# A change to a kernel

A Trainium2 kernel in raw Bass. Each change is traced through the code before it is run; then its result is given, and at the end why.

## The inputs

From the reference program:

~~~python
kernel_name = 'mk_macaron_d1_jaxref_r4_a535d3'
~~~

The reference program's inputs, by name, type and shape:

~~~text
L0_attn_x: float32 [1, 4096, 256]
L0_attn_WQ: float32 [16, 16, 256]
L0_attn_WK: float32 [16, 16, 256]
L0_attn_WV: float32 [16, 16, 256]
L0_attn_WO: float32 [16, 256, 16]
L0_ffn_W_exp: float32 [256, 1024]
L0_ffn_b_exp: float32 [1024]
L0_ffn_up_weights: float32 [10, 512, 2, 2]
L0_ffn_up_bias: float32 [1024]
L0_ffn_down_weights: float32 [10, 512, 2, 2]
L0_ffn_W_con: float32 [1024, 256]
L0_ffn_b_con: float32 [256]
L0_ffn_down_bias: float32 [256]
~~~

## The kernel

This version passes the check below. Parts that the changes do not touch are left out, as marked.

~~~python
import concourse.bass as bass
from concourse import mybir
from contextlib import ExitStack
f32 = mybir.dt.float32
f32r = mybir.dt.float32r
i32 = mybir.dt.int32
bf16 = mybir.dt.bfloat16
ALU = mybir.AluOpType
ACT = mybir.ActivationFunctionType
AX = mybir.AxisListType
S, D, H, DH = 4096, 256, 16, 16
HID, STAGES = 1024, 10
P = 128
TILE = 512
NT = S // TILE
NB = S // P
BT = TILE // P
DK = D // P
HB = HID // P
INNER = 7
DV = DH + 1
PARTS = 2
# ... lines 23 to 25 left out
SC = GROUPS * DH
# ... lines 27 to 29 left out
ORDER = [5, 4, 3, 2, 1, 0, 6, 7]
# ... lines 31 to 33 left out
LAST = {j: max(n for n, (a, _) in enumerate(CH) if a == j) for j in range(NT)}
# ... lines 35 to 37 left out
NU = len(UNITS)
UNIT_N = H * NU
GROUP = 3
GROUP_N = UNIT_N // GROUP + 1
VALUES_BEHIND = 3
FINAL_BEHIND = 3
S_BANKS = 3
P_BUFFERS = 8
C_BUFFERS = 6
FOLD_WIDTHS = (256,)
# ... lines 48 to 53 stand in the diff
H_AHEAD = 7
MX0_FIRST = (BT - 1) * BT
LAST_LEFT = len(MX0[NT - 2]) - 4
SLICE = 2 * 16
# ... lines 58 to 65 left out
def place(j):
    return (j + 2) % NT
W_LEN = w_offset(INNER)
MU_ORDER = (0, 2, 1, 3)
# ... lines 70 to 76 stand in the diff
        X = sb("X", [P, NB, D])
        OA = sb("OA", [P, NB, D])
        V = sb("V", [P, NB, H, DV])
        KT = sb("KT", [P, S])
        QT = sb("QT", [P, S])
        PG = sb("PG", [P, HB, TILE])
        PB = [PG[:, i, :] for i in range(P_BUFFERS)]
        VH = sb("VH", [P, NB, DV])
        MU, MUL = sb("MU", [P, DK, HID]), sb("MUL", [P, DK, HID])
        MD = sb("MD", [P, HB, D])
        WQ, WK, WO = (sb(n, [P, DK, D]) for n in ("WQ", "WK", "WO"))
        XN = sb("XN", [P, BT, D])
        XTH, XTL = (sb(n, [P, DK, TILE]) for n in ("XTH", "XTL"))
        X2 = sb("X2", [P, PARTS, DK, TILE])
        X2H, X2L = X2[:, 0, :, :], X2[:, 1, :, :]
        W2 = sb("W2", [P, PARTS, 3, DK, D])
        WH, WL = W2[:, 0, :, :, :], W2[:, 1, :, :, :]
        G = PG
        SP3 = [OA[:, 16 + 4 * i:20 + 4 * i, :].rearrange("p a b -> p (a b)")
               .rearrange("p (k t) -> p k t", k=PARTS) for i in range(4)]
        XN2A = OA[:, 0:BT, :]
        OS3 = sb("OS3", [P, O_BUFFERS, P])
        OS = [OS3[:, i, :] for i in range(O_BUFFERS)]
        MASK = sb("MASK", [P, TILE + 3 * P], bf16)
# ... lines 101 to 107 left out
        OB = sb("OB", [P, D])
        OB2 = OS3[:, 0:D // P, :].rearrange("p a b -> p (a b)")
        BNS = sb("BNS", [P, NB, 6])
        LN = sb("LN", [P, 4, NB])
        MEAN = sb("MEAN", [P, NB])
        RSTD = sb("RSTD", [P, NB])
        MXP = sb("MXP", [P, NB, NT])
        NEGM = sb("NEGM", [P, NB // 2])
        MP = sb("MP", [P, 2, PARTS, NB // 2])
        MT = [sb(f"MT{i}", [P, Q32]) for i in range(2)]
        PS = ctx.enter_context(nc.psum_tensor("PS", [P, 8 * 512], f32))
# ... lines 119 to 122 left out
        def y_bank(b, y=None):
            return bank((4 if y == Y_W0 else 6) + b % 2, D)
# ... lines 125 to 127 left out
            TURNS += h[:H_AHEAD] + ([("qk", (t - 1) * 4 + w) for w in range(4)] if t else []) + h[H_AHEAD:]
        def turn_bank(kind, i):
            return 2 + TURNS.index((kind, i)) % 2
        def before_in_bank(kind, i):
# ... lines 132 to 139 stand in the diff
        g_ = G[:, :, :].rearrange("p a b -> p (a b)")
        def wide(i):
# ... lines 142 to 147 stand in the diff
        FOLD_A = 2 * HB * (D + 1)
        FU, FD = fold_scratch(oa), fold_scratch(vv)
        V_TAIL = NB * H * DV - DK * D
        WV = vv[:, V_TAIL:V_TAIL + DK * D].rearrange("p (k d) -> p k d", k=DK)
        BW = D + 1
        WE = g_[:, 0:HB * BW].rearrange("p (b d) -> p b d", b=HB)
        WC = MD
# ... lines 155 to 157 left out
        AT = oa[:, FOLD_A:FOLD_A + HID]
        def wc_block(b):
            return WC[:, b, :]
        o_parts = nc.dram_tensor("o_parts", [H, Q32, S], f32).ap()
        scratch = {n: nc.dram_tensor(f"{n}_parts", [PARTS, H * DH, S], f32).ap() for n in "qk"}
        const_rdy, dve_seq, pool_seq = sem("const_rdy"), sem("dve_seq"), sem("pool_seq")
        in_up, in_down = ([sem(f"{n}{s}") for s in range(INNER)] for n in ("in_up", "in_down"))
        in_we, in_wc, in_d, in_proj, in_bias = (
            sem(n) for n in ("in_we", "in_wc", "in_d", "in_proj", "in_bias"))
        x_in = [sem(f"x_in{t}") for t in range(NT)]
        a_up, a_down = sem("a_up"), sem("a_down")
        fold_ps, mix_a, mix_v, mu_ps, mu_ev, mu_low, xt_high = (
            sem(n) for n in ("fold_ps", "mix_a", "mix_v", "mu_ps", "mu_ev", "mu_low", "xt_high"))
        at_ps, at_ev, md_ps, md_ev, gb_rdy, ob_rdy = (
            sem(n) for n in ("at_ps", "at_ev", "md_ps", "md_ev", "gb_rdy", "ob_rdy"))
        bns_done, ln_step, var_rdy, std_rdy = sem("bns_done"), sem("ln_step"), sem("var_rdy"), sem("std_rdy")
        xn_rdy, tr_ps, xt_rdy, xb_rdy = sem("xn_rdy"), sem("tr_ps"), sem("xt_rdy"), sem("xb_rdy")
        ot_rdy, x2_half = sem("ot_rdy"), sem("x2_half")
        w_high, w_low, x2_high, x2_rdy = sem("w_high"), sem("w_low"), sem("x2_high"), sem("x2_rdy")
        os_out = [sem(f"os_out{i}") for i in range(O_BUFFERS)]
        ld_o = [sem(f"ld_o{i}") for i in range(2)]
        h_ps, gelu_done, y_ps, y_ev = sem("h_ps"), sem("gelu_done"), sem("y_ps"), sem("y_ev")
        qk_ps, hi_done, parts_done = (
            sem(n) for n in ("qk_ps", "hi_done", "parts_done"))
        parts_out = [sem(f"parts_out{i}") for i in range(4)]
        v_ps, v_ev = sem("v_ps"), sem("v_ev")
        att_init = sem("att_init")
        ld_ck, ld_cq, ld_nk, ld_nq = ([sem(f"ld_{n}{t}") for t in range(NT)] for n in ("ck", "cq", "nk", "nq"))
        m_ld = [sem("m_ld0"), sem("m_ld1")]
        m_ld_n = [sem("m_ld_n0"), sem("m_ld_n1")]
        st_ps, exp_done, masked, pv_done = sem("st_ps"), sem("exp_done"), sem("masked"), sem("pv_done")
        mx_copied, fold_step, mx_folded = sem("mx_copied"), sem("fold_step"), sem("mx_folded")
        vh_rdy = [sem(f"vh_rdy{t}") for t in range(NT)]
# ... lines 191 to 196 stand in the diff
            return 2 * t - 1 if t else 0
        def seq_p(t):
            return 2 * t + 2 if t < NT - 1 else 2 * NT - 1
        def seq_f2(k):
# ... lines 201 to 208 left out
        def mx0_beside(t):
            late = [(t - 2, i) for i in range(MX0_FIRST, len(MX0[t - 2]))] if t >= 2 else []
            soon = [(t - 1, i) for i in range(min(MX0_FIRST, len(MX0[t - 1])))] if 1 <= t < NT else []
            if t == NT - 1:
                soon = soon[:LAST_LEFT]
            if t == NT:
                late = [(NT - 2, i) for i in range(LAST_LEFT, len(MX0[NT - 2]))]
            return [late[i:i + 2] for i in range(0, len(late), 2)], soon
        def pair(late, place):
            k = ("h5", "qk", "h7", "v").index(place)
            return late[k] if k < len(late) else []
        def beside_y(late, soon, t, b):
            left = [item for p in late[3 if t == NT - 1 else 4:] for item in p] if t < NT else []
            return (left[BT:] + soon)[BT * (b - 1):BT * b] if b else left[0:BT]
        x_v = x.rearrange("(t b p) d -> t p b d", p=P, b=BT)
        def tile_blocks(t):
            return slice(t * BT, (t + 1) * BT)
        def block_at(t, b):
            return slice(t * BT + b, t * BT + b + 1)
# ... lines 228 to 241 left out
        def mix_steps(down):
            order = (9, 8, 7) if down else (7, 8, 9)
            wt = DD if down else DU
            for k, s in enumerate(order):
# ... lines 246 to 251 left out
        def mix_src(down, k, b):
            if k == 0:
                return wc_block(b) if down else bank(b, BW)
            w = D if down else BW
            return (T0, T1)[k % 2][:, b, 0:w]
        def mix_dst(down, k, b):
            w = D if down else BW
            return (T1, T0)[k % 2][:, b, 0:w]
        O_SUM = bank(O_BANK, P)
# ... lines 261 to 270 left out
        VALUES_IN, first = [], 0
        for g in range(GROUP_N):
            last = min(GROUP * (g + 1) - VALUES_BEHIND, UNIT_N) if g < GROUP_N - 1 else UNIT_N
            stop = next((u + 1 for u in range(first, last) if ends_tile(u)), last)
            VALUES_IN.append(range(first, stop))
            first = stop
        def tile_ended(n):
            h, n = divmod(n, NCH)
            return [(h, j) for j in range(NT) if 0 <= h < H and LAST[j] == n]
# ... lines 280 to 288 left out
        COPY_N = {u: n for n, u in enumerate(u for u in range(MX_UNITS) if copied(u))}
# ... lines 290 to 294 left out
        def split_items(i):
            h, grp = divmod(i, 2)
            first, last = (LAST[ORDER[FIRST_ROWS - 1]] + 1) * BT if grp else 0, NU if grp else (
                LAST[ORDER[FIRST_ROWS - 1]] + 1) * BT
            return [h * NU + m - MX_AHEAD for m in range(first, last) if h * NU + m >= MX_AHEAD]
        def split_group(i):
            return split_items(i)[-1] // GROUP + 1
        def splits_in(g):
            return [(i, k) for i in range(1, 2 * H) for k in range(4) if split_group(i) + k // GROUP == g]
# ... lines 304 to 319 left out
        def _(sp):
# ... lines 321 to 332 left out
            for b, d in ((b_con, OB[:, :]), (down_b, OB2)):
                sp.dma_start(d, b.rearrange("(o d) -> o d", o=1).to_broadcast([P, D])).then_inc(in_bias, 16)
            for d, w in ((WQ, wq), (WK, wk), (WV, wv), (WO, wo)):
                sp.dma_start(d[:, :, :], w.rearrange("(k p) n -> p k n", p=P)).then_inc(in_proj, 16)
            def load_k(kt, h, c, sig):
                ts, hs = slice(c * TILE, (c + 1) * TILE), slice(h * DH, (h + 1) * DH)
                sp.dma_start(kt[0:2 * DH, ts], scratch["k"][0:2, hs, ts]).then_inc(sig, 16)
                sp.dma_start(kt[2 * DH:3 * DH, ts], scratch["k"][0:1, hs, ts]).then_inc(sig, 16)
            def load_q(qt, h, j, sig):
                ts, hs = slice(j * TILE, (j + 1) * TILE), slice(h * DH, (h + 1) * DH)
                to = slice(place(j) * TILE, (place(j) + 1) * TILE)
                sp.dma_start(qt[0:2 * DH, to], scratch["q"][0:1, hs, ts].to_broadcast([2, DH, TILE])).then_inc(sig, 16)
                sp.dma_start(qt[2 * DH:3 * DH, to], scratch["q"][1:2, hs, ts]).then_inc(sig, 16)
            def load_m(i):
                g = i % 2
                sp.wait_ge(mt_ev, i + 1)
                half = NB // 2
                c0 = (1 - g) * (S // 2)
                for to, sig in ((CQ, m_ld[g]), (NQ, m_ld_n[g])) if i >= 2 * (H - 1) else ((CQ, m_ld[g]),):
# ... lines 352 to 354 left out
            def store_sums(h, j):
                q = h * NT + RANK[j]
                sp.wait_ge(os_ev, q + 1)
                sp.dma_start(o_parts[h, :, j * TILE:(j + 1) * TILE].rearrange("v (b t) -> b v t", b=BT),
                             OS[q % O_BUFFERS][:, :]).then_inc(os_out[q % O_BUFFERS], 16)
            def load_sums(k):
                j = tile_at(k)
                q = (H - 1) * NT + k
# ... lines 363 to 365 left out
                ts = slice(j * TILE, (j + 1) * TILE)
                for i in range(DK):
                    hs = slice(i * P // DH, (i + 1) * P // DH)
                    sp.dma_start(OT[k % 2][:, i, :], o_parts[hs, 0:DH, ts]).then_inc(ld_o[k % 2], 16)
                    sp.dma_start(SUMS[k % 2][:, i, :], o_parts[hs, DH:DV, ts].to_broadcast([P // DH, DH, TILE])
                                 ).then_inc(ld_o[k % 2], 16)
            def store_part(t, w):
                part = PART_AT[w]
                sp.wait_ge(parts_done, t * 4 + w + 1 + FREE_QK)
                dst = scratch["q" if part < 2 else "k"][:, (part % 2) * P:(part % 2 + 1) * P, t * TILE:(t + 1) * TILE]
# ... lines 376 to 395 left out
            for s in range(-AHEAD, H * NCH + 3):
                for i in range(1, 2 * H):
# ... lines 398 to 400 left out
                j, c = CH[n] if h < H - 1 else (0, 1)
# ... lines 402 to 409 left out
                j, c = CH[n] if 0 <= h < H - 1 else (0, 1)
# ... lines 411 to 419 left out
                for h, j in tile_ended(s - 3):
                    if h == H - 1 and RANK[j] < 2:
# ... lines 422 to 430 left out
            for g in range(2):
                sp.wait_ge(m_ld[g], 16 * BT * H)
                sp.wait_ge(m_ld_n[g], 16 * BT)
        @block.gpsimd
        def _(pool):
# ... lines 436 to 444 left out
            nc.gpsimd.affine_select(out=MASK[:, :], in_=MASK[:, :], compare_op=ALU.is_ge, fill=-1e30, base=3 * P,
                                    pattern=[[-1, TILE + 3 * P]], channel_multiplier=1).then_inc(const_rdy, 1)
# ... lines 447 to 452 left out
            inner_product(nc.gpsimd, FD, link, in_down)
            pool.sem_inc(a_down, 1)
            def add_bias(t, n):
                pool.wait_ge(xn_rdy, n + 1)
# ... lines 457 to 464 stand in the diff
                    pool.sem_inc(passed[0], 1)
                nc.gpsimd.tensor_copy(VH[:, c * BT:(c + 1) * BT, :],
                                      V[:, c * BT:(c + 1) * BT, h, :]).then_inc(vh_rdy[c], 1)
# ... lines 468 to 475 left out
            def fold(u):
# ... lines 477 to 480 left out
                for k, w in enumerate(FOLD_WIDTHS):
                    done = steps + 3 * k
                    d = c[:, w:2 * w]
                    nc.gpsimd.tensor_tensor(d, d, c[:, 0:w], ALU.subtract).then_inc(fold_step, 1)
# ... lines 485 to 487 left out
                    last = nc.gpsimd.tensor_tensor(c[:, 0:w], d, c[:, 0:w], ALU.add)
                    if w != FOLD_WIDTHS[-1]:
                        last.then_inc(fold_step, 1)
                        pool.wait_ge(fold_step, done + 3)
                last.then_inc(mx_folded, 1)
            def copies_v_in(g):
                for u in group_units(g - 2) if g >= 2 else ():
                    h, _, j, c, k = unit(u)
                    if j == NT - 1 and k == BT - 1 and h < H - 1:
# ... lines 497 to 503 stand in the diff
                for u in items_in(g):
                    if copied(u):
                        fold(u)
                copies_v_in(g)
            def low_hidden(k):
                for b in range(HB):
                    pool.wait_ge(gelu_done, (k + NT) * HB + b + 1 + FREE_H)
                    nc.gpsimd.tensor_tensor(GL[:, b, :].bitcast(f32r), G[:, b, :], GH[:, b, :], ALU.subtract
                                            ).then_inc(gl_rdy, 1)
# ... lines 513 to 516 left out
        def _(act):
            act.sem_inc(gelu_done, FREE_H)
# ... lines 519 to 524 left out
            def std(k, cols):
                act.wait_ge(var_rdy, k + 1)
                nc.scalar.activation(LN[:, 3, cols], LN[:, 2, cols], ACT.Sqrt).then_inc(std_rdy, 1)
            def mix_a_side(down, stages, blocks=range(HB)):
                for k, b, ia, ib, wa, wb in mix_steps(down):
# ... lines 530 to 535 left out
                    nc.scalar.activation(TT[:, b, 0:D if down else BW], mix_src(down, k, ia), ACT.Copy,
                                         scale=wa).then_inc(mix_a, 1)
            std(0, slice(0, 2 * BT))
            act.wait_ge(in_d, 16)
            mix_a_side(0, (0, 1, 2))
            for n, i in enumerate(MU_ORDER):
# ... lines 542 to 547 stand in the diff
                    act.wait_ge(h_ps, n * HB + b + 1)
                    src = bank(turn_bank("h", n * HB + b) if isinstance(n, int) and n < NT else 2 + b % 4)
                    if n >= NT:
# ... lines 551 to 556 stand in the diff
                for i in range(2):
                    act.wait_ge(at_ps, i + 1)
                    nc.scalar.activation(AT[:, i * 512:(i + 1) * 512], bank(6 + i), ACT.Copy).then_inc(at_ev, 1)
                for i in range(4):
                    act.wait_ge(md_ps, i + 1)
                    nc.scalar.activation(MD[:, 2 * i:2 * i + 2, :].rearrange("p a b -> p (a b)"), bank(5 + i % 3), ACT.Copy,
                                         scale=0.5).then_inc(md_ev, 1)
            def high_weights():
                act.wait_ge(in_proj, 64)
                for i, w in enumerate((WQ, WK, WV)):
                    nc.scalar.activation(WH[:, i, :, :].bitcast(f32r), w[:, :, :], ACT.Copy
                                         ).then_inc(w_high, 1)
            def high_parts(t):
                for w in range(4):
                    act.wait_ge(parts_out[w], t * 16 + 16)
                    act.wait_ge(qk_ps, t * 4 + w + 1)
                    nc.scalar.activation(SP3[w][:, 0, :].bitcast(f32r), bank(turn_bank("qk", t * 4 + w)), ACT.Copy).then_inc(hi_done, 1)
            def take_v(t, blocks=range(BT)):
                for b in blocks:
                    act.wait_ge(v_ps, t * BT + b + 1)
                    nc.scalar.activation(V[:, t * BT + b, :, 0:DH],
                                         y_bank(b).rearrange("p (h v) -> p h v", v=DH), ACT.Copy
                                         ).then_inc(v_ev, 1)
# ... lines 580 to 585 stand in the diff
                    nc.scalar.activation(EXP_FIRST[:, :], ident[:, 0:1], ACT.Exp)
                    act.wait_ge(tr_ps, seq_p(t - 1) + 1)
                    nc.scalar.activation(X2H[:, 1, :].bitcast(f32r), bank(1), ACT.Copy).then_inc(x2_half, 1)
                if t == 0:
# ... lines 590 to 595 left out
                    gelus(0, 0, range(6, H_AHEAD))
                elif t < NT:
                    gelus(t, t, range(H_AHEAD))
                if t:
# ... lines 600 to 610 stand in the diff
                _, _, j, c, k = unit(u)
                q0 = P * k if j == c else 0
                if u >= P_BUFFERS:
                    act.wait_ge(pv_done, u - P_BUFFERS + 1)
                act.wait_ge(st_ps, u + 1)
                nc.scalar.activation(PB[u % P_BUFFERS][:, q0:TILE], bank(s_bank(u))[:, q0:TILE],
                                     ACT.Exp, scale=1.0 / DH ** 0.5).then_inc(exp_done, 1)
            def copy_maxima(u):
# ... lines 619 to 625 left out
                nc.scalar.activation(COPY[n % C_BUFFERS], bank(mx_bank(u)), ACT.Copy).then_inc(mx_copied, 1)
            def take_sums(u):
# ... lines 628 to 632 left out
                nc.scalar.activation(OS[q % O_BUFFERS][:, :], O_SUM, ACT.Copy).then_inc(os_ev, 1)
            for g in range(GROUP_N):
# ... lines 635 to 637 left out
                    if copied(u):
                        copy_maxima(u)
                for u in VALUES_IN[g]:
                    if ends_tile(u):
# ... lines 642 to 651 stand in the diff
            seq = [0]
            def link(ins):
                seq[0] += 1
                ins.then_inc(dve_seq, 1)
# ... lines 656 to 671 left out
            def finish_stats(k, cols, w, done, before_std=None, here=False):
# ... lines 673 to 675 left out
                L = [LN[:, i, 0:w] for i in range(4)]
                me, mo = BNS[:, cols, 1], BNS[:, cols, 4]
                ve, vo = BNS[:, cols, 2], BNS[:, cols, 5]
                dve.wait_ge(bns_done, done)
                nc.vector.tensor_tensor(L[0], me, mo, ALU.add)
                step(nc.vector.tensor_tensor(L[1], me, mo, ALU.subtract), 1)
                nc.vector.tensor_scalar(MEAN[:, cols], L[0], 0.5, None, ALU.mult)
                step(nc.vector.tensor_tensor(L[2], L[1], L[1], ALU.mult), 2)
                step(nc.vector.tensor_tensor(L[0], ve, vo, ALU.add), 3)
                step(nc.vector.tensor_scalar(L[1], L[0], 1.0 / D, EPS, ALU.mult, ALU.add), 4)
# ... lines 686 to 688 left out
                if here:
                    dve.wait_ge(var_rdy, k + 1)
                    r, v = RSTD[:, cols], L[2]
                    link(nc.vector.tensor_scalar(r.bitcast(i32), v.bitcast(i32), 1, None, ALU.logical_shift_right))
                    link(nc.vector.tensor_scalar(r.bitcast(i32), r.bitcast(i32), -1, RSQRT_BITS, ALU.mult, ALU.add))
                    for n in range(3):
                        link(nc.vector.tensor_tensor(L[0], r, r, ALU.mult))
                        link(nc.vector.scalar_tensor_tensor(L[1], L[0], -0.5, v, ALU.mult, ALU.mult))
                        last = nc.vector.scalar_tensor_tensor(r, L[1], 1.5, r, ALU.add, ALU.mult)
                        if n < 2:
                            link(last)
                    step(last, 5)
# ... lines 701 to 703 left out
                step(nc.vector.reciprocal(RSTD[:, cols], L[3]), 5)
            def normalize(dst, t, before):
                if before is not None:
                    dve.wait_ge(tr_ps, before)
                for b in range(BT):
                    last = nc.vector.tensor_scalar(
                        dst[:, b, :], X[:, block_at(t, b), :].rearrange("p o d -> p (o d)"),
                        MEAN[:, block_at(t, b)], RSTD[:, block_at(t, b)], ALU.subtract, ALU.mult)
                last.then_inc(xn_rdy, 1)
            def mix_v_side(down, stages, blocks=range(HB)):
                for i, (k, b, ia, ib, wa, wb) in enumerate(mix_steps(down)):
# ... lines 715 to 719 left out
                    nc.vector.scalar_tensor_tensor(mix_dst(down, k, b), mix_src(down, k, ib), wb,
                                                   TT[:, b, 0:D if down else BW], ALU.mult, ALU.add
                                                   ).then_inc(mix_v, 1)
            def scale_down():
                for k, b, ia, ib, wa, wb in mix_steps(1):
                    if k == 0:
                        nc.vector.tensor_scalar(TT[:, b, 0:D], mix_src(1, 0, ia), wa, None, ALU.mult).then_inc(mix_a, 1)
            def take_transposed_parts(t, seq):
                dve.wait_ge(tr_ps, seq + 1)
                b = tr_bank(seq) * 512
                src = PS[:, b:b + DK * 512].rearrange("p (k t) -> p k t", k=DK)
                nc.vector.tensor_copy(XTH[:, :, :].bitcast(f32r), src).then_inc(xt_high, 1)
                dve.wait_ge(xt_high, t + 1)
                nc.vector.tensor_tensor(XTL[:, :, :].bitcast(f32r), src, XTH[:, :, :], ALU.subtract
                                        ).then_inc(xt_rdy, 1)
            finish_stats(0, slice(0, 2 * BT), 2 * BT, 2 * BT)
# ... lines 736 to 739 left out
            def projected_parts(t):
                dve.wait_ge(tr_ps, seq_p(t) + 1)
                src = PS[:, 0:DK * 512].rearrange("p (k t) -> p k t", k=DK)
                nc.vector.tensor_copy(X2H[:, :, :].bitcast(f32r), src).then_inc(x2_high, 1)
                dve.wait_ge(x2_high, t + 1)
                nc.vector.tensor_tensor(X2L[:, :, :].bitcast(f32r), src, X2H[:, :, :], ALU.subtract
                                        ).then_inc(xt_rdy, 1)
            def projected_parts_last(t):
# ... lines 748 to 750 left out
                nc.vector.tensor_tensor(X2L[:, 0, :].bitcast(f32r), bank(0), X2H[:, 0, :], ALU.subtract
                                        ).then_inc(x2_rdy, 1)
                dve.wait_ge(x2_half, 1)
                nc.vector.tensor_tensor(X2L[:, 1, :].bitcast(f32r), bank(1), X2H[:, 1, :], ALU.subtract
                                        ).then_inc(xt_rdy, 1)
            def low_projections():
                for i, w in enumerate((WQ, WK, WV)):
                    dve.wait_ge(w_high, i + 1)
                    nc.vector.tensor_tensor(WL[:, i, :, :].bitcast(f32r), w[:, :, :], WH[:, i, :, :], ALU.subtract
                                            ).then_inc(w_low, 1)
            def low_weights():
                for n, i in enumerate(MU_ORDER):
                    cols = slice((i % 2) * 512, (i % 2 + 1) * 512)
                    dve.wait_ge(mu_ev, n + 1)
                    nc.vector.tensor_tensor(MUL[:, i // 2, cols].bitcast(f32r), bank(2 + n), MU[:, i // 2, cols],
                                            ALU.subtract).then_inc(mu_low, 1)
            def split_step(g, grp, k):
                i = 2 * g + grp
                nb = NB // 2
# ... lines 770 to 776 left out
                else:
# ... lines 778 to 780 left out
                    elif k == 2:
                        ins = nc.vector.tensor_tensor(mp[1].bitcast(f32r), r, mp[0], ALU.subtract)
# ... lines 783 to 785 left out
            def residual_block(t, y, b, beside=()):
                for item in beside:
                    maximum0(*item)
                dve.wait_ge(y_ps, y * BT + b + 2)
                xb = X[:, block_at(t, b), :].rearrange("p o d -> p (o d)")
                nc.vector.tensor_tensor(xb, y_bank(b, y), xb, ALU.add).then_inc(y_ev, 1)
# ... lines 792 to 795 left out
            def low_parts(t, beside):
                for w in range(4):
                    u = t * 4 + w
                    dve.wait_ge(hi_done, u + 1)
                    nc.vector.tensor_tensor(SP3[w][:, 1, :].bitcast(f32r), bank(turn_bank("qk", u)), SP3[w][:, 0, :],
                                            ALU.subtract).then_inc(parts_done, 1)
                    if w == 1:
                        for item in beside:
                            maximum0(*item)
            def maximum0(j, i):
                n, qs = MX0[j][i]
                maximum(MX0_START[j] + i, n, qs)
            def maximum(seq, n, qs, b=None):
                j, c = CH[n]
                b = 4 + qs % 2 if b is None else b
# ... lines 811 to 821 left out
            for t in range(NT + 1):
                late, soon = mx0_beside(t)
                if t == 0:
                    low_weights()
                    dve.wait_ge(mix_v, 3 * HB)
                    nc.vector.tensor_tensor(GB[:, :], T1[:, :, D], UB, ALU.add).then_inc(gb_rdy, 1)
# ... lines 828 to 834 left out
                else:
                    finish_stats(t + 1, slice((t - 1) * BT, t * BT), BT, NB + t * BT,
                                 here=t < NT)
                    normalize(XN2A, t - 1, seq_p(t - 2) + 1 if t > 1 else None)
                    for item in beside[2:]:
                        maximum0(*item)
# ... lines 841 to 844 left out
                for item in pair(late, "h5") if t < NT else late[0] + late[1]:
                    maximum0(*item)
# ... lines 847 to 853 left out
                if t:
                    low_parts(t - 1, pair(late, "qk") if t < NT else ())
                if t < NT:
                    for item in pair(late, "h7"):
                        maximum0(*item)
# ... lines 859 to 863 left out
                if t < NT:
                    for item in pair(late, "v") if t != NT - 1 else ():
                        maximum0(*item)
                    dve.wait_ge(xb_rdy, t + 1)
                    for b in range(BT):
                        beside = beside_y(late, soon, t, b)
                        residual_block(t, t, b, beside[:2] if b == BT - 1 else beside)
                        if t:
                            dve.wait_ge(y_ev, t * BT + b + 1 + FREE_Y)
                            stats(t, b)
                        if t == 0 and b == 1:
                            finish_stats(1, slice(2 * BT, NB), NB - 2 * BT, NB)
# ... lines 876 to 884 stand in the diff
                _, n, j, c, qs = unit(max_item(u))
                dve.wait_ge(mx_folded, COPY_N[u] + 1)
                nc.vector.tensor_reduce(MXP[:, BT * place(j) + qs, c:c + 1], COPY[COPY_N[u] % C_BUFFERS][:, 0:FOLD_WIDTHS[-1]],
                                        AX.X, ALU.max).then_inc(mx_red, 1)
# ... lines 889 to 898 left out
            def scaled(k):
                dve.wait_ge(ld_o[k % 2], 16 * 2 * DK * (k // 2 + 1))
# ... lines 901 to 903 left out
            def projected(k, y):
                t = tile_at(k)
                for b in range(BT):
                    residual_block(t, y, b)
                residual_stats(t, y)
                finish_stats(k + NT + 2, tile_blocks(t), BT, 2 * NB + k * BT + BT, here=k == 0)
# ... lines 910 to 918 stand in the diff
                scaled(k + 1)
                projected(k + 1, y_w(k + 1))
                normalize(XN, tile_at(k + 1), seq_f2(k) + 1)
                dve.wait_ge(xb_rdy, k + NT + 1)
# ... lines 923 to 930 left out
        def _(pe):
            mm = nc.tensor.matmul
            pe.sem_inc(y_ps, 1)
# ... lines 934 to 936 left out
            for b in range(HB):
                mm(bank(b, BW), AU[:, b * P:(b + 1) * P], WE[:, b, :], start=True, stop=True).then_inc(fold_ps, 1)
            pe.wait_ge(mix_v, HB)
            def transposes(src, src_rdy, n, seq):
# ... lines 941 to 943 left out
                for k in range(DK):
                    for b in range(BT):
                        last = nc.tensor.transpose(bank(tr_bank(seq) + k)[:, b * P:(b + 1) * P],
                                                   src[:, b, k * P:(k + 1) * P], ident[:, :])
                last.then_inc(tr_ps, 1)
            def turn_free(kind, i):
                before = before_in_bank(kind, i)
                if before and before[0] == "h":
                    pe.wait_ge(gelu_done, before[1] + 1 + FREE_H)
                elif before:
                    pe.wait_ge(parts_done, before[1] + 1 + FREE_QK)
            def fold_down():
                pe.wait_ge(a_down, 1)
                for i in range(2):
                    for k in range(4):
                        b = 4 * i + k
                        last = nc.tensor.transpose(PS[:, (6 + i) * 512 + k * P:(6 + i) * 512 + (k + 1) * P],
                                                   AD[:, b * P:(b + 1) * P], ident[:, :])
                    last.then_inc(at_ps, 1)
                pe.wait_ge(at_ev, 2)
                pe.wait_ge(mix_v, 6 * HB)
                for i in range(4):
                    if i == 3:
                        pe.wait_ge(md_ev, 1)
                    for k in range(2):
                        b = 2 * i + k
                        last = mm(bank(5 + i % 3)[:, k * D:(k + 1) * D], AT[:, b * P:(b + 1) * P],
                                  T1[:, b, 0:D], start=True, stop=True)
                    last.then_inc(md_ps, 1)
            def up_block(b, dst, beside=()):
                for k in range(DK):
                    for w, x in ((MU, XTH), (MU, XTL), (MUL, XTH)):
                        last = mm(dst, w[:, k, b * P:(b + 1) * P].bitcast(f32r), x[:, k, :].bitcast(f32r),
                                  start=(k == 0 and x is XTH and w is MU), stop=(k == DK - 1 and w is MUL))
                    if k < DK - 1:
                        for item in beside:
                            maximum0(*item)
                last.then_inc(h_ps, 1)
            def v_blocks(t, behind_v, beside=()):
                pe.wait_ge(xt_rdy, seq_p(t) + 1)
                for b in range(BT):
                    if b == 2:
                        for item in beside:
                            maximum0(*item)
# ... lines 988 to 993 left out
                    cols = slice(b * P, (b + 1) * P)
                    for k in range(DK):
                        high, low = WH[:, 2, k, :], WL[:, 2, k, :]
                        for i, (x, wt) in enumerate(((X2H, high), (X2H, low), (X2L, high))):
                            last = mm(y_bank(b), x[:, k, cols].bitcast(f32r), wt.bitcast(f32r),
                                      start=(k == 0 and i == 0), stop=(k == DK - 1 and i == 2))
                    last.then_inc(v_ps, 1)
            def y_block(b, lhs, rhs, nk, beside=(), y=None):
                for k in range(nk):
                    last = mm(y_bank(b, y), lhs[:, k, b * P:(b + 1) * P], rhs[:, k, :],
                              start=(k == 0), stop=(k == nk - 1))
                    if k % 4 == 3:
# ... lines 1006 to 1011 stand in the diff
                    for loaded in (ld_nk[j], ld_nq[j], ld_ck[j], ld_cq[j]):
                        pe.wait_ge(loaded, SLICE)
                pe.wait_ge(mx_red, seq + 1)
                n, qs = MX0[j][i]
                maximum(seq, n, qs, 4 + qs % 2, QT[:, :], KT[:, :], P)
            def maximum(seq, n, qs, b, q=NQ, k=NK, rows=SC):
                j, c = CH[n]
                w = (qs + 1) * P if j == c else TILE
                mm(bank(b, w), q[0:rows, (BT * place(j) + qs) * P:(BT * place(j) + qs + 1) * P].bitcast(f32r),
                   k[0:rows, c * TILE:c * TILE + w].bitcast(f32r), start=True, stop=True).then_inc(mx_ps, 1)
# ... lines 1022 to 1032 left out
            for n, i in enumerate(MU_ORDER):
                pe.wait_ge(mix_v, 2 * HB + 4 * (i % 2) + 4)
                for k in range(4):
                    last = nc.tensor.transpose(bank(2 + n)[:, k * P:(k + 1) * P],
                                               T1[:, (i % 2) * 4 + k, (i // 2) * P:(i // 2 + 1) * P], ident[:, :])
                last.then_inc(mu_ps, 1)
            for t in range(NT + 1):
                late, soon = mx0_beside(t)
                if t < NT:
                    pe.wait_ge(xt_rdy, seq_f(t) + 1)
                    for b in range(H_AHEAD):
# ... lines 1044 to 1048 left out
                        up_block(b, bank(turn_bank("h", t * HB + b)), pair(late, "h5") if b == H_AHEAD - 1 else ())
                else:
                    transposes(XN2A, xn_rdy, seq_p(t - 1), seq_p(t - 1))
                    for item in late[0] + late[1]:
                        maximum0(*item)
                if t:
                    if t == 1:
                        pe.wait_ge(w_low, 3)
# ... lines 1057 to 1061 left out
                    for w in range(4):
# ... lines 1063 to 1065 left out
                        cols = slice((part % 2) * P, (part % 2 + 1) * P)
                        for k in range(DK):
                            if t == NT and w == 0 and k:
                                pe.wait_ge(xt_rdy, seq_p(t - 1) + 1)
                            high, low = WH[:, part // 2, k, cols], WL[:, part // 2, k, cols]
                            for i, (wt, x) in enumerate(((high, X2H), (high, X2L), (low, X2H))):
                                last = mm(bank(turn_bank("qk", u)), wt.bitcast(f32r), x[:, k, :].bitcast(f32r),
                                          start=(k == 0 and i == 0), stop=(k == DK - 1 and i == 2))
                        last.then_inc(qk_ps, 1)
                        if t < NT and w == 1:
                            for item in pair(late, "qk"):
                                maximum0(*item)
                if t < NT:
                    for b in range(H_AHEAD, HB):
                        turn_free("h", t * HB + b)
                        up_block(b, bank(turn_bank("h", t * HB + b)), pair(late, "h7") if b == HB - 1 else ())
# ... lines 1082 to 1085 left out
                if t and t != NT - 1:
                    v_blocks(t - 1, t == NT, pair(late, "v") if t < NT else ())
                if t < NT:
                    pe.wait_ge(gelu_done, t * HB + HB + FREE_H)
                    if t == 0:
                        pe.wait_ge(md_ev, 4)
                    for b in range(BT):
                        if b < 2 and 0 < t < NT - 1:
                            pe.wait_ge(v_ev, (t - 1) * BT + b + 3 + FREE_V)
                        elif b < 2 and t == NT - 1:
                            pe.wait_ge(v_ev, (t - 1) * BT + FREE_V)
# ... lines 1097 to 1103 stand in the diff
            pe.wait_ge(att_init, 1)
            pe.wait_ge(const_rdy, 2)
            def scores(u):
                h, n, j, c, k = unit(u)
# ... lines 1108 to 1120 left out
                if u == MX_UNITS + S_BANKS:
                    pe.wait_ge(mx_red, H * NMX + FREE_MX)
# ... lines 1123 to 1128 left out
                mm(bank(s_bank(u))[:, q0:TILE], kt[0:SM, kb * P:(kb + 1) * P].bitcast(f32r),
                   qt[0:SM, place(j) * TILE + q0:(place(j) + 1) * TILE].bitcast(f32r),
                   start=True, stop=True).then_inc(st_ps, 1)
            def values(u):
# ... lines 1133 to 1141 left out
                for qs in range(kb if j == c else 0, BT):
                    last = mm(O_SUM[qs * Q32:qs * Q32 + DV, :], VH[:, c * BT + kb, :],
                              PB[u % P_BUFFERS][:, qs * P:(qs + 1) * P],
                              start=(j == c and kb == 0), stop=(c == 0 and kb == (qs if j == c else BT - 1)))
                last.then_inc(pv_done, 1)
            def y_blocks(y, blocks, lhs, rhs, nk):
                for b in blocks:
                    pe.wait_ge(y_ev, y * BT + b + 1)
                    y_block(b, lhs, rhs, nk, y=y)
# ... lines 1151 to 1159 left out
            for g in range(GROUP_N):
# ... lines 1161 to 1167 left out
                last_head = g - (H - 1) * NU // GROUP
                for b in range(BT):
                    if last_head == WO_AT[b]:
                        if b == 0:
                            pe.wait_ge(mx_red, H * NMX + FREE_MX)
                            pe.wait_ge(ot_rdy, 1)
                        y_blocks(Y_W0, (b,), XT2B, WO, DK)
                if last_head == XT_AT:
                    transposes(XN, xn_rdy, 2 * NT, seq_f2(0))
# ... lines 1177 to 1190 stand in the diff
                    pe.wait_ge(gelu_done, (k + NT) * HB + b + 1)
                    up_block(b, bank(2 + b % 4))
            pe.wait_ge(exp_done, UNIT_N)
            pe.wait_ge(os_ev, H * NT)
            for k in range(NT - 1):
                up2(k)
# ... lines 1197 to 1203 stand in the diff
            up2(NT - 1)
            y2_blocks(NT - 1, Y_LAST, range(BT))
def kernel(L0_attn_x, L0_attn_WQ, L0_attn_WK, L0_attn_WV, L0_attn_WO, L0_ffn_W_exp, L0_ffn_b_exp,
           L0_ffn_up_weights, L0_ffn_up_bias, L0_ffn_down_weights, L0_ffn_W_con, L0_ffn_b_con, L0_ffn_down_bias):
# ... lines 1208 to 1218 left out
    def heads_last(w):
        return np.asarray(w).transpose(2, 0, 1).reshape(D, H * DH)
    arrays = {
        "x": np.asarray(L0_attn_x).reshape(S, D),
# ... lines 1223 to 1233 left out
        "wo": np.asarray(L0_attn_WO).transpose(0, 2, 1).reshape(H * DH, D),
# ... lines 1235 to 1238 left out
    out = nc.dram_tensor("out", (S, D), f32, kind="ExternalOutput").ap()
    program(nc, *ins, out)
    r = run_bass_kernel_spmd(nc, [arrays], core_ids=[0])
    return r.results[0]["out"].reshape(1, S, D)
~~~

## The check

Each version is built for the chip and then run in the instruction-level simulator with its race detector on. The run must end, and the outputs must be finite and agree with the reference within bounds. A version can fail by a data race, a semaphore race, a deadlock, NaN or inf, wrong values, a read of memory that it has not written, or a refusal by the build. The simulator fills memory that was never written with NaN and refuses most reads of bytes that still belong to an earlier tile.

## Change 1, to the kernel above

~~~diff
--- before.py
+++ after.py
@@ -48,6 +48,7 @@
 FOLD_STEPS = 3 * len(FOLD_WIDTHS) - 1
 K_FIRST = {c: min(n for n, (_, a) in enumerate(CH) if a == c) for c in range(NT)}
 FIRST_ROWS = 4
+FIRST_V = NB - 2 * BT
 MX0 = [[(CH.index((j, c)), qs) for c in range(j, -1, -1) for qs in range(BT) if CH.index((j, c)) < AHEAD]
        for j in range(NT)]
 MX0_START = [sum(len(m) for m in MX0[:j]) for j in range(NT)]
@@ -70,7 +71,9 @@
 def program(nc, x, w_exp_t, up_w, outer, down_w, w_con, b_con, down_b, wq, wk, wv, wo, out):
     ctx = ExitStack()
     with ctx:
+        AT_BYTE = {}
         def sb(name, shape, dt=f32):
+            AT_BYTE[name] = nc.sbuf_base
             return ctx.enter_context(nc.sbuf_tensor(name, shape, dt))
         def sem(name):
             return ctx.enter_context(nc.semaphore(name))
@@ -132,8 +135,7 @@
             n = TURNS.index((kind, i))
             return TURNS[n - 2] if n >= 2 else None
         GH, GL = (t[:, :].rearrange("p (b t) -> p b t", b=HB) for t in (KT, QT))
-        MDH = W2[:, :, :, :, :].rearrange("p a w k d -> p (a w k d)")[:, 0:HB * D].rearrange("p (b d) -> p b d", b=HB)
-        MDL = X2[:, :, :, :].rearrange("p a k t -> p (a k t)").rearrange("p (b d) -> p b d", b=HB)
+        KEPT = W2[:, :, :, :, :].rearrange("p a w k d -> p (a w k d)")[:, 0:HB // 2 * D]
         CK, CQ, NK, NQ = KT[0:NEXT, :], QT[0:NEXT, :], KT[NEXT:P, :], QT[NEXT:P, :]
         oa = OA[:, :, :].rearrange("p a b -> p (a b)")
         vv = V[:, :, :, :].rearrange("p a b c -> p (a b c)")
@@ -142,6 +144,23 @@
             return oa[:, i * DK * TILE:(i + 1) * DK * TILE].rearrange("p (k t) -> p k t", k=DK)
         COPY = [oa[:, 5 * DK * TILE + i * TILE:5 * DK * TILE + (i + 1) * TILE] for i in range(C_BUFFERS)]
         OT, SUMS, XT2B = [wide(i) for i in range(2)], [wide(2 + i) for i in range(2)], wide(4)
+        def rounded_at(name, home, first, n):
+            return nc.alloc_sbuf_tensor_at(name, [P, n], f32, offset=AT_BYTE[home] + 4 * first)
+        GH0_OA = rounded_at("GH0_OA", "OA", BT * D, (HB - 2) * TILE)
+        GH0_V = rounded_at("GH0_V", "V", FIRST_V * H * DV, 2 * TILE)
+        MDH_V = rounded_at("MDH_V", "V", FIRST_V * H * DV + 2 * TILE, HB // 2 * D)
+        MDH_Q, MDH_K = (rounded_at(f"MDH_{w}", w, 0, DK * D) for w in ("WQ", "WK"))
+        MDL_ALL = rounded_at("MDL", "MD", 0, HB * D)
+        GL0_ALL = rounded_at("GL0", "PG", 0, HB * TILE)
+        def pieces(t, w, n):
+            return [t[:, i * w:(i + 1) * w] for i in range(n)]
+        GH0, GL0 = pieces(GH0_OA, TILE, HB - 2) + pieces(GH0_V, TILE, 2), pieces(GL0_ALL, TILE, HB)
+        MDH_HOMES = [MDH_Q[:, :], MDH_K[:, :]] + pieces(MDH_V, DK * D, 2)
+        MDH0 = [b for t in MDH_HOMES for b in pieces(t, D, 2)]
+        MDH = MDH0[0:HB // 2] + pieces(KEPT, D, HB // 2)
+        MDL = pieces(MDL_ALL, D, HB)
+        GH2, GL2 = ([t[:, b, :] for b in range(HB)] for t in (GH, GL))
+        XTH_ALL = XTH[:, :, :].rearrange("p k t -> p (k t)")
         def fold_scratch(t):
             w, a = t[:, 0:W_LEN], FOLD_A
             return dict(w=w, a=[t[:, a:a + HID], t[:, a + HID:a + 2 * HID]])
@@ -191,6 +210,7 @@
         mx_ps, mx_red, m_step, mt_ev = (sem(n) for n in ("mx_ps", "mx_red", "m_step", "mt_ev"))
         os_ev, out_done = sem("os_ev"), sem("out_done")
         mdh_rdy, mdl_rdy, gl_rdy = sem("mdh_rdy"), sem("mdl_rdy"), sem("gl_rdy")
+        gh_rdy, mdh_kept, mdh_back, ones_rdy = (sem(n) for n in ("gh_rdy", "mdh_kept", "mdh_back", "ones_rdy"))
         passed = [sem(f"passed_{e}") for e in ("pool", "dve", "pe", "sp")]
         FREE_Y, FREE_H, FREE_QK, FREE_V, FREE_MX = 2, 4, 4, 2, 2
         def seq_f(t):
@@ -457,8 +477,23 @@
                 nc.gpsimd.tensor_tensor(X[:, tile_blocks(t), :], X[:, tile_blocks(t), :],
                                         OB[:, :].unsqueeze(1).to_broadcast([P, BT, D]), ALU.add).then_inc(xb_rdy, 1)
             pool.wait_ge(ob_rdy, 1)
+            def low_second():
+                pool.wait_ge(mdh_rdy, len(MDH_HOMES))
+                pool.wait_ge(y_ps, BT + 1)
+                for i, high in enumerate(MDH_HOMES):
+                    nc.gpsimd.tensor_tensor(MDL_ALL[:, i * DK * D:(i + 1) * DK * D].bitcast(f32r),
+                                            MD[:, 2 * i:2 * i + 2, :].rearrange("p a b -> p (a b)"), high, ALU.subtract).then_inc(mdl_rdy, 1)
+            def low_gelu(t):
+                for b in range(HB):
+                    pool.wait_ge(gh_rdy, (t - 1) * HB + b + 1)
+                    nc.gpsimd.tensor_tensor(GL0[b].bitcast(f32r), G[:, b, :], GH0[b], ALU.subtract).then_inc(gl_rdy, 1)
             for t in range(NT):
                 add_bias(t, seq_f(t))
+                if t == 1:
+                    low_second()
+                if t:
+                    low_gelu(t)
+            nc.gpsimd.tensor_copy(XTH_ALL.bitcast(f32r), MDH_V[:, :]).then_inc(mdh_kept, 1)
             def copy_v(h, c):
                 if h:
                     pool.wait_ge(pv_done, (h - 1) * NU + (CH.index((NT - 1, c)) + 1) * BT)
@@ -497,7 +532,11 @@
                         copy_v(h + 1, c)
             pool.wait_ge(v_ev, NT * BT + FREE_V)
             for c in ORDER:
+                if c == FIRST_V // BT:
+                    pool.wait_ge(ones_rdy, 1)
                 copy_v(0, c)
+            pool.wait_ge(mdh_kept, 1)
+            nc.gpsimd.tensor_copy(KEPT.bitcast(f32r), XTH_ALL).then_inc(mdh_back, 1)
             for g in range(GROUP_N):
                 for u in group_units(g):
                     mask(u)
@@ -542,6 +581,15 @@
                 act.wait_ge(mu_ps, n + 1)
                 nc.scalar.activation(MU[:, i // 2, (i % 2) * 512:(i % 2 + 1) * 512].bitcast(f32r), bank(2 + n), ACT.Copy
                                      ).then_inc(mu_ev, 1)
+            def high_gelu(t, b):
+                act.wait_ge(gelu_done, t * HB + b + 1 + FREE_H)
+                nc.scalar.activation(GH0[b].bitcast(f32r), G[:, b, :], ACT.Copy).then_inc(gh_rdy, 1)
+            def high_second():
+                act.wait_ge(w_low, 3)
+                act.wait_ge(md_ev, 4)
+                for i, high in enumerate(MDH_HOMES):
+                    nc.scalar.activation(high.bitcast(f32r), MD[:, 2 * i:2 * i + 2, :].rearrange("p a b -> p (a b)"),
+                                         ACT.Copy).then_inc(mdh_rdy, 1)
             def gelus(n, y, blocks=range(HB)):
                 act.wait_ge(y_ps, y * BT + 1)
                 for b in blocks:
@@ -551,6 +599,8 @@
                         nc.scalar.activation(GH[:, b, :].bitcast(f32r), src, ACT.Gelu, bias=GB[:, b:b + 1])
                     nc.scalar.activation(G[:, b, :], src, ACT.Gelu, bias=GB[:, b:b + 1]
                                          ).then_inc(gelu_done, 1)
+                    if 0 < n < NT and b:
+                        high_gelu(n, b - 1)
             nc.scalar.activation(SQRT_FIRST[:, :], ident[:, 0:1], ACT.Gelu)
             act.wait_ge(gb_rdy, 1)
             def take_md():
@@ -580,6 +630,7 @@
             for t in range(NT + 1):
                 if t == NT:
                     nc.scalar.activation(SQRT_FIRST[:, :], ident[:, 0:1], ACT.Sqrt)
+                    act.wait_ge(mdh_kept, 1)
                     take_v(t - 2, range(BT - 1))
                     std(t + 1, slice(0, BT))
                     take_v(t - 2, range(BT - 1, BT))
@@ -600,11 +651,14 @@
                     high_parts(t - 1)
                 if t < NT:
                     gelus(t, t, range(H_AHEAD, HB))
+                    if t:
+                        high_gelu(t, HB - 1)
                 if t == 0:
                     take_md()
                     high_weights()
                     std(1, slice(0, NB - 2 * BT))
                     nc.scalar.activation(SQRT_FIRST[:, :], ident[:, 0:1], ACT.Gelu)
+                    high_second()
                 if t and t != NT - 1:
                     take_v(t - 1)
             def exponential(u):
@@ -642,10 +696,10 @@
                         take_sums(u)
             for k in range(NT - 1):
                 if k:
-                    act.wait_ge(gl_rdy, k * HB)
+                    act.wait_ge(gl_rdy, (NT - 1 + k) * HB)
                 gelus(k + NT, y_f2(k) - 1)
                 std(k + NT + 3, slice(0, BT))
-            act.wait_ge(gl_rdy, (NT - 1) * HB)
+            act.wait_ge(gl_rdy, 2 * (NT - 1) * HB)
             gelus(2 * NT - 1, Y_LAST)
         @block.vector
         def _(dve):
@@ -876,9 +930,11 @@
                             low_projections()
                             dve.wait_ge(at_ps, 2)
                             dve.wait_ge(w_low, 3)
-                            nc.vector.memset(V[:, :, :, DH:DV], 1.0)
+                            nc.vector.memset(V[:, 0:FIRST_V, :, DH:DV], 1.0)
                     if t == 0:
                         residual_stats(t, t)
+            dve.wait_ge(mdh_kept, 1)
+            nc.vector.memset(V[:, FIRST_V:NB, :, DH:DV], 1.0).then_inc(ones_rdy, 1)
             dve.wait_ge(v_ev, NT * BT + FREE_V)
             nc.vector.memset(O_SUM, 0.0).then_inc(att_init, 1)
             def final_maximum(u):
@@ -910,9 +966,7 @@
             scaled(0)
             projected(0, Y_W0)
             normalize(XN, tile_at(0), None)
-            nc.vector.tensor_copy(MDH.bitcast(f32r), MD[:, :, :]).then_inc(mdh_rdy, 1)
-            dve.wait_ge(mdh_rdy, 1)
-            nc.vector.tensor_tensor(MDL.bitcast(f32r), MD[:, :, :], MDH, ALU.subtract).then_inc(mdl_rdy, 1)
+            dve.wait_ge(mdh_back, 1)
             take_transposed_parts(NT, seq_f2(0))
             for k in range(NT - 1):
                 t = tile_at(k)
@@ -1006,6 +1060,23 @@
                         for item in beside[k // 4 * 2:k // 4 * 2 + 2]:
                             maximum0(*item)
                 last.then_inc(y_ps, 1)
+            def split_y_block(b, y, high, low, first, rest, n, beside=()):
+                products = [(i, w, g) for i in range(HB) for w, g in ((high, first), (low, first))]
+                last_low = [(i, high, rest) for i in range(HB)]
+                if b or y is not None:
+                    products = [p for i in range(HB) for p in (*products[2 * i:2 * i + 2], last_low[i])]
+                else:
+                    products = products + last_low
+                cols = slice(b * P, (b + 1) * P)
+                for m, (i, w, g) in enumerate(products):
+                    if b == 0 and g is rest:
+                        pe.wait_ge(gl_rdy, n * HB + i + 1)
+                    last = mm(y_bank(b, y), g[i][:, cols].bitcast(f32r), w[i].bitcast(f32r),
+                              start=m == 0, stop=m == len(products) - 1)
+                    if m % 12 == 11:
+                        for item in beside[m // 12 * 2:m // 12 * 2 + 2]:
+                            maximum0(*item)
+                last.then_inc(y_ps, 1)
             def maximum0(j, i):
                 seq = MX0_START[j] + i
                 if i == 0:
@@ -1097,7 +1168,13 @@
                             pe.wait_ge(y_ev, t * BT + b + 1)
                         else:
                             pe.wait_ge(y_ev, t * BT + b + 1)
-                        y_block(b, G, MD, HB, beside_y(late, soon, t, b))
+                        if t:
+                            if b == 0:
+                                pe.wait_ge(gh_rdy, t * HB)
+                                pe.wait_ge(mdl_rdy, len(MDH_HOMES))
+                            split_y_block(b, None, MDH0, MDL, GH0, GL0, t - 1, beside_y(late, soon, t, b))
+                        else:
+                            y_block(b, G, MD, HB, beside_y(late, soon, t, b))
                 if t == NT - 1:
                     v_blocks(t - 1, False)
             pe.wait_ge(parts_done, 4 * NT + FREE_QK)
@@ -1177,14 +1254,7 @@
             def y2_blocks(k, y, blocks):
                 for b in blocks:
                     pe.wait_ge(y_ev, y * BT + b + 1)
-                    cols = slice(b * P, (b + 1) * P)
-                    for i in range(HB):
-                        if b == 0:
-                            pe.wait_ge(gl_rdy, k * HB + i + 1)
-                        for w, g in ((MDH, GH), (MDL, GH), (MDH, GL)):
-                            last = mm(y_bank(b, y), g[:, i, cols].bitcast(f32r), w[:, i, :].bitcast(f32r),
-                                      start=(i == 0 and w is MDH and g is GH), stop=(i == HB - 1 and g is GL))
-                    last.then_inc(y_ps, 1)
+                    split_y_block(b, y, MDH, MDL, GH2, GL2, k + NT - 1)
             def up2(k):
                 pe.wait_ge(xt_rdy, seq_f2(k) + 1)
                 for b in range(HB):
@@ -1197,7 +1267,7 @@
                 pe.wait_ge(ot_rdy, k + 2)
                 y_blocks(y_w(k + 1), range(BT), XT2B, WO, DK)
                 if k == 0:
-                    pe.wait_ge(mdl_rdy, 1)
+                    pe.wait_ge(mdh_back, 1)
                 y2_blocks(k, y_f2(k), range(BT - 1))
                 transposes(XN, xn_rdy, k + 2 * NT + 1, seq_f2(k + 1))
                 y2_blocks(k, y_f2(k), range(BT - 1, BT))
~~~

### Trace

1. Hunks in order.
   - `FIRST_V = NB - 2 * BT` is 24.
   - `AT_BYTE` records `nc.sbuf_base` per tensor.
   - Old `MDH` (W2) and `MDL` (X2) go; `KEPT` is the first 1024 floats of W2.
   - `rounded_at` aliases are added over OA, V, WQ, WK, MD and PG.
   - There are four new semaphores.
   - Pool gains `low_second`, `low_gelu`, the copies to XTH and back to KEPT, and a wait on `ones_rdy`.
   - ACT gains `high_gelu`, `high_second` and a wait on `mdh_kept`; its `gl_rdy` counts shift.
   - DVE's memset of V is split; its MDH/MDL work becomes a wait on `mdh_back`.
   - PE gains `split_y_block`, used for turns 1 to 7 and for `y2_blocks`.

2. Extents, in floats.
   - OA has 8192. `GH0_OA` starts at BT*D = 1024 and is 6*512 = 3072 long, so [1024, 4096). Does it hit `XN2A`? That is [0, 1024). `SP3` starts at block 16, which is 4096, and `AT` at 2*8*257 = 4112. It fits exactly.
   - V has 32*272 = 8704. `GH0_V` is [6528, 7552) and `MDH_V` is [7552, 8576), inside V.
   - WQ and WK hold 512 each, matching DK*D. MD holds 2048, PG 4096 and XTH 1024, all matching.
   - The aliases add no space. Tensor sizes before the homes are multiples of 128 bytes (VH is 2176 bytes), so the recorded base is the real start. How the builder treats `alloc_sbuf_tensor_at` is not visible.

3. Does `MDH_V` overwrite live data? WV is [8192, 8704), overlapping it. `high_second` first does `act.wait_ge(w_low, 3)`, after DVE's last read of WQ, WK and WV; ACT's own reads are in `high_weights`, and their `w_high` precedes those `w_low` increments. The fold scratch's `a` areas end at 4112+2048 = 6160, below 6528. `md_ev` 4 puts the fold's T1 and AT reads behind. No live overlap is printed.

4. Can `w_low` 3 deadlock? DVE reaches `low_projections` at t=0, b=1, after `finish_stats(1)`, which needs `std(1)`. ACT issues `high_weights` and `std(1)` before `high_second`. PE's turn-0 y blocks need from ACT only `md_ev` 4 and the gelus, also earlier. No cycle.

5. MD becomes MDL in place. `low_second` waits for `mdh_rdy` 4 (all ACT reads) and `y_ps` BT+1 = 5. `y_ps` starts at 1 and tile 0 adds 4, so PE's raw MD reads are complete. PE waits for `mdl_rdy` 4 at turn 1. MDL has its own name, written only as f32r; the same holds for GL0, GH0 and the MDH homes, so each f32r operand has an f32r writer.

6. `high_gelu` trips. In turn t, `range(7)` gives b=1..6, splitting blocks 0..5. `range(7, 8)` splits block 6, and the added call splits block 7. Thus `gh_rdy` ends at 8t, and PE waits `t * HB`. Turn 0 is excluded by `0 < n`, second-phase gelus by `n < NT`. ACT waits for its own `gelu_done`, t*8+b+1+4, before reading G.

7. `low_gelu(t)` waits `(t-1)*8+b+1`, then overwrites G[b] with GL0[b]. ACT has already read G[b] by that increment. Can turn t+1's gelu overwrite GL0 while PE reads it? `gelus` waits `y_ps` at (t+1)*4+1, which includes all four y blocks of turn t. GH0 is rewritten after the same wait. The first exponentials into PB wait on `st_ps`, and PE matmuls complete in program order per the Trainium skill's TensorE page, so turn 7's reads are finished.

8. `gl_rdy` counts. Main turns t=1..7 give 56. PE uses n=t-1, so 1..8 at t=1 and 49..56 at t=7. The second phase uses n=k+7, so k=0 waits 57..64 and k=7 waits 113..120. ACT before k=1 waits 64, and before the last waits 112 = 56+56. Each equals the old count plus 56.

9. `split_y_block`. It has 24 products. At b=0 with y=None, 16 come with GH0 and then 8 with GL0, each preceded by its `gl_rdy` wait. Otherwise each i contributes high·first, low·first and high·rest. `start` is only at m=0 and `stop` only at 23. `beside` is issued at m=11 and 23 with slices 0:2 and 2:4, as the old k=3 and k=7 gave, so the `maximum0` order matches DVE's. `y_bank(b, None)` is 6+b%2, as in the old call.

10. Could Pool's order stall the ring? Pool runs `add_bias(t)`, then `low_gelu(t)`. DVE's turn t needs `xb_rdy` t+1, issued after `low_gelu(t-1)`, which needs only earlier ACT gelus. Those need `h_ps` and earlier y blocks. `add_bias(1)` needs XN of tile 1, made during turn 0. No cycle appears.

11. V tiles 6 and 7 share bytes with GH0 and MDH. `take_v` at turn 6 writes tile 5, blocks 20..23, below 24. Tile 6 is taken at t=NT, after `mdh_kept`; its `v_ps` comes after PE's turn-7 y matmuls. Pool's GH0_V and MDH_V reads precede `mdh_kept`. So ACT's write is ordered against both readers.

12. XTH as a parking place. Pool writes it after `low_gelu(7)`, whose last wait implies all 64 `h_ps`, so PE's XTH reads are done. The next DVE write, `take_transposed_parts(NT, ...)`, follows `mdh_back`. KEPT covers WH's q and k parts. Pool writes it after `v_ev` for all 32 blocks, and the final qk matmuls precede the final v matmuls on PE. PE waits for `mdh_back` at k=0 before using it. Index check: `MDH0[4:8]` came from `MDH_V`, and `MDH` puts KEPT's pieces at 4..7.

13. Ones columns. The early memset stops at block 24, leaving MDH_V and GH0_V alone. The late one follows `mdh_kept` and DVE's last `y_ps` wait, so all readers are done. It touches column 16 while `take_v` writes 0..15, which are disjoint. `copy_v(0, c)` goes 5,4,3,2,1,0,6,7; the wait at c=6 also covers 7. Neither DVE's nor ACT's `mdh_kept` wait depends on the V copies.

14. Hidden lines could reuse WQ, WK or XTH in attention, but nothing printed does. Semaphores grow by four, and a rough count of the printed ones stays under the 256 on the core, of which some are reserved. ACT writes GH0 into SBUF and Pool touches no PSUM, so operands are legal.

15. The riskiest access is ACT's `take_v` of tile 6 over MDH_V and GH0_V. It is closed by `act.wait_ge(mdh_kept, 1)` together with `v_ps` behind turn 7's y matmuls. No fault was found; what remains is the aliasing allocator and the unseen lines. The forecast is a pass.

Verdict before the run: it passes the check (chance of passing: 83 in 100).

### Result

The version failed with a data race.

~~~text
RaceCondition: Single-core race (core 0)
READ(KT) without proper synchronization with prior op WRITE(KT) which is Activation instruction #2804, but this READ is only synchronized with Activation instructions through #2803.
Prior Instruction I-13630 : ACT Activation wait:S[h_ps]>=69 out=[dt.float32r@KT_set+2048:[[4096, 128], [1, 512]]] in=[dt.float32@PS_set+1024:[[4096, 128], [1, 512]], dt.float32@GB_set+4:[[8, 128], [1, 1]], 1, 0] func=ActivationFunctionType.Gelu 
Current Instruction I-43384 :  PE Matmult out=[dt.float32@PS_set+3072:[[4096, 128], [1, 256]]] in=[dt.float32r@W2_set:[[3072, 128], [1, 256]], dt.float32r@KT_set+2048:[[4096, 128], [1, 128]]] start_tensor_calc=False stop_tensor_calc=False tile_size=(128, 128) tile_position=(0, 0) 
~~~

## Trying a fix

The race is a PE read of KT at element 2048, which is `GH[:, 4, :]`, against ACT's Gelu write, whose `h_ps` wait for 69 is `n * HB + b + 1` with n=8, b=4. In `split_y_block` with `y` given, block i's products are high·first, low·first, high·rest, but the wait stands only before `g is rest`. At i=4 PE has waited only for block 3's `gl_rdy` 60, and up2's last `gelu_done` wait, 72, also ends at block 3 because of FREE_H=4. The removed loop waited before all three products. A repair must wait for `gl_rdy` before the first product of each block; Pool subtracts only after that block's `gelu_done`, which follows the GH write. Turns 1 to 7 already have `gh_rdy` for GH0, so only the `y` form needs the earlier wait.

~~~diff
--- before.py
+++ after.py
@@ -1070,5 +1070,5 @@
                 cols = slice(b * P, (b + 1) * P)
                 for m, (i, w, g) in enumerate(products):
-                    if b == 0 and g is rest:
+                    if b == 0 and (g is rest if y is None else m % 3 == 0):
                         pe.wait_ge(gl_rdy, n * HB + i + 1)
                     last = mm(y_bank(b, y), g[i][:, cols].bitcast(f32r), w[i].bitcast(f32r),
~~~

With `y` given, m = 0, 3, 6 and so on is the first product of each i, so the wait for `n * HB + i + 1` covers GH and GL of that block, as the removed loop did. Counts and the number of waits stay the same, and Pool needs nothing from these matmuls to raise them. The main-turn form is unchanged. The remaining risk is a fault in the later second phase or the aliases, which this stop hid. Chance of passing: 88 in 100.

The patched version passed the check.

The pass confirms that the earlier wait orders the second-phase GH reads, and no further fault showed; the patched version was not run on a chip. The patch cures the fault. For b = 0 it gives up the overlap of high·first and low·first with Pool's subtraction for the same block. Those two need only the GH write, so a `gelu_done` wait that counts that block's gelu is another possible mend, untested here. The statement above that a repair must wait for `gl_rdy` before the first product is therefore too strong: what must come first is a wait that covers the block's GH write.

## Why change 1 failed

By the Trainium skill's architecture page, engines run in parallel and synchronise only through semaphores, so a wait guards only what PE issues after it. Before the change, the wait in `y2_blocks` stood above all three products of a block and so guarded the GH reads as well as the GL read. A chip could read stale GH too, although intervening PE work may hide it; that was not run.

The trace in hindsight. Step 9 went wrong. It listed the second-phase products as "high·first, low·first and high·rest" but did not place the wait in that order; it then checked `start`, `stop` and `beside`. Turns 1 to 7 have `pe.wait_ge(gh_rdy, t * HB)` for `first`, and the `y2_blocks` path has no counterpart. Step 8 recounted the `gl_rdy` values correctly but never asked which reads each wait precedes.

The removed hunk shows the answer: its `if b == 0:` wait stands above `for w, g in ((MDH, GH), (MDL, GH), (MDH, GL))`. Looking next for any other wait that covers GH leads to the `gelu_done` wait in `up2`, and subtracting `FREE_H` from its count shows that it covers only half of the blocks. Step 15 called `take_v` the riskiest access and found no fault; the `GH2` read was the missing candidate.

To carry over. When a wait moves to a later instruction, as when two loops are merged into a shared helper, list every access that the old wait guarded, and check each caller for another wait that covers the accesses now made before it.
